# A change to a kernel

A Trainium2 kernel in raw Bass. Each change is traced through the code before it is run; then its result is given, and at the end why.

## The inputs

From the reference program:

~~~python
kernel_name = 'mk_metaformer_d2_conv_nchw256_c907f2'
~~~

The reference program's inputs, by name, type and shape:

~~~text
x: float32 [1, 256, 64, 64]
L0_conv_w_qkv: float32 [768, 256]
L0_conv_w_proj: float32 [256, 256]
L0_conv_temperature: float32 [8, 1, 1]
L0_ffn_router_w: float32 [8, 256]
L0_ffn_w1: float32 [8, 256, 256]
L0_ffn_b1: float32 [8, 256]
L0_ffn_w2: float32 [8, 256, 256]
L0_ffn_b2: float32 [8, 256]
L1_conv_theta_w: float32 [128, 256]
L1_conv_theta_b: float32 [128]
L1_conv_phi_w: float32 [128, 256]
L1_conv_phi_b: float32 [128]
L1_conv_g_w: float32 [128, 256]
L1_conv_g_b: float32 [128]
L1_conv_wz_w: float32 [256, 128]
L1_conv_wz_b: float32 [256]
L1_ffn_Wg: float32 [256, 8]
L1_ffn_bg: float32 [8]
L1_ffn_W1: float32 [8, 256, 1024]
L1_ffn_b1: float32 [8, 1024]
L1_ffn_W2: float32 [8, 1024, 256]
L1_ffn_b2: float32 [8, 256]
~~~

## The kernel

This version passes the check below. Parts that the changes do not touch are left out, as marked.

~~~python
from contextlib import ExitStack
import concourse.bass as bass
from concourse import mybir
F32 = mybir.dt.float32
F16 = mybir.dt.float16
BF16 = mybir.dt.bfloat16
I32 = mybir.dt.int32
ACT = mybir.ActivationFunctionType
ALU = mybir.AluOpType
AX = mybir.AxisListType
ds = bass.ds
P = 128
D = 256
KB = D // P
HW = 64
S = HW * HW
NT = S // P
GT = 4
NG = NT // GT
HEADS = 8
# ... lines 21 to 24 left out
W_SCALE = 64.0
QK_SCALE = 64.0
# ... lines 27 to 29 left out
VN = 2 * DH + 1
# ... lines 31 to 34 left out
CHUNK = 512
# ... lines 36 to 42 left out
def semaphore(nc, name):
# ... lines 44 to 71 left out
        sb = lambda name, shape, dt=F32: ctx.enter_context(nc.sbuf_tensor("qkv_" + name, shape, dt))
        ps = lambda name, shape: ctx.enter_context(nc.psum_tensor("qkv_" + name, shape, F32))
        sem = lambda name: semaphore(nc, "qkv_" + name)
# ... lines 75 to 78 left out
        mv = sb("mv", [P, NT, 2])
        sd = sb("sd", [P, NT])
        rstd = sb("rstd", [P, NT])
        rstd_w = sb("rstd_w", [P, NT])
        eps = sb("eps", [P, 1])
# ... lines 84 to 105 left out
        rooted = sem("rooted")
        scaled = sem("scaled")
# ... lines 108 to 113 left out
        step = sem("step")
# ... lines 115 to 200 left out
            def scales(g):
                c = slice(g * GT, (g + 1) * GT)
                dve.wait_ge(rooted, g + 1)
                dve.reciprocal(rstd[:, c], sd[:, c]).then_inc(scaled, 1)
                dve.wait_ge(scaled, 2 * g + 1)
                dve.tensor_scalar(rstd_w[:, c], rstd[:, c], 1.0 / W_SCALE, None, ALU.mult).then_inc(scaled, 1)
# ... lines 207 to 325 left out
        sb = lambda name, shape, dt: ctx.enter_context(nc.sbuf_tensor(name, shape, dt))
        ps = lambda name, shape, dt=F32: ctx.enter_context(nc.psum_tensor(name, shape, dt))
        sem = lambda name: semaphore(nc, name)
        GC = GROUP * CHUNK
        ZROWS = E_N * REGION // (HEADS * NCH * P)
        def high(p):
            return p[:, :].bitcast(BF16).rearrange("p (n two) -> p n two", two=2)[:, :, 1]
# ... lines 333 to 339 left out
        shift = sb("shift", [P, HEADS], F32)
        warm = sb("warm", [P, 1], F32)
# ... lines 342 to 504 left out
            def low(c, g):
                dve.wait_ge(prob_ready, c * NGRP + g + 1)
                p, l = prob[g % PBUF], plow[g % PBUF]
                n = CHUNK * (GROUP - 1 if g in FULL else GROUP)
                dve.tensor_tensor(l[:, 0:n], p[:, 0:n], high(p)[:, 0:n], ALU.subtract).then_inc(low_ready, 1)
# ... lines 510 to 592 left out
E_N = 8
TOP = 2
ET = P
REGION = S
MAXT = (TOP * S + E_N * (ET - 1)) // ET
SROWS = E_N * REGION + P
NR = 4
RW = D + 1 + NR
SPARE = TOP * S
YROWS = SPARE + 2 * NR * P
BIG = 1e30
G = 8
NGR = NT // G
RING = 2 * G
def turn_and_split_weights(nc, name, weights, ident32):
    N = len(weights)
    ctx = ExitStack()
    with ctx:
        sb = lambda n, shape, dt: ctx.enter_context(nc.sbuf_tensor(name + n, shape, dt))
        wn = [sb(f"wn{i}", [P, rows // P, cols], F32) for i, (_, rows, cols, _, _) in enumerate(weights)]
        wt = [sb(f"wt{i}", [P, cols // P, rows], F32) for i, (_, rows, cols, _, _) in enumerate(weights)]
        pt = [ctx.enter_context(nc.psum_tensor(name + f"pt{i}", [P, 512], F32)) for i in range(N)]
        w_in = [semaphore(nc, name + f"w_in{i}") for i in range(N)]
        turned = semaphore(nc, name + "turned")
        scaled = semaphore(nc, name + "scaled")
# ... lines 618 to 646 left out
def project_attention(nc, x_dram, w_dram, aout, ident32, tok, stats):
    ctx = ExitStack()
    with ctx:
        sb = lambda name, shape, dt: ctx.enter_context(nc.sbuf_tensor(name, shape, dt))
        ps = lambda name, shape: ctx.enter_context(nc.psum_tensor(name, shape, F32))
        sem = lambda name: semaphore(nc, name)
# ... lines 653 to 667 left out
        summed = sem("pj_summed")
# ... lines 669 to 690 left out
        def _(dve):
# ... lines 692 to 696 left out
            with dve.Fori(0, NG // 2) as it:
                for u in range(2 * GT):
# ... lines 699 to 702 left out
                    dve.scalar_tensor_tensor(out=t, in0=pp[u % 2][:, 0:D], scalar=1.0 / W_SCALE, in1=t,
                                             op0=ALU.mult, op1=ALU.add).then_inc(summed, 1)
                    dve.wait_ge(summed, tile + 3)
                    dve.bn_stats(stats[:, ds(tile, 1), :].squeeze(1), t)
        @block.tensor
        def _(pe):
            pe.sem_inc(x_turned, 2 * GT)
            pe.wait_ge(al_ready, AQ)
            with pe.Fori(0, NG // 2) as it:
                for u in range(2):
                    pe.wait_ge(x_in[u], it * 16 + 16)
                    for t in range(GT):
                        i = u * GT + t
                        tile = it * (2 * GT) + i
                        pe.wait_ge(summed, tile + 1)
# ... lines 718 to 728 left out
def make_routing_constants(nc, below, ones, steps, first, tile_no, tok2, base):
    made = semaphore(nc, "rc_set")
    with nc.sbuf_tensor("rc_regions", [P, E_N], F32) as regions, nc.Block() as block:
        @block.gpsimd
        def _(pool):
            pool.memset(ones[:, :], 1.0).then_inc(made, 1)
# ... lines 735 to 741 left out
            pool.iota(steps[:, :], pattern=[[ET, S // ET]], base=0, channel_multiplier=0,
                      allow_small_or_imprecise_dtypes=True).then_inc(made, 1)
            pool.iota(first[:, :], pattern=[[-1, E_N]], base=E_N, channel_multiplier=0,
                      allow_small_or_imprecise_dtypes=True).then_inc(made, 1)
            pool.iota(tile_no[:, :], pattern=[[1, MAXT]], base=0, channel_multiplier=0,
                      allow_small_or_imprecise_dtypes=True).then_inc(made, 1)
# ... lines 748 to 755 stand in the diff
    ctx = ExitStack()
    with ctx:
        sb = lambda n, shape, dt=F32: ctx.enter_context(nc.sbuf_tensor(name + n, shape, dt))
        ps = lambda n, shape, dt=F32: ctx.enter_context(nc.psum_tensor(name + n, shape, dt))
        sem = lambda n: semaphore(nc, name + n)
        A = [P, G, E_N]
# ... lines 762 to 769 stand in the diff
        b1n = sb("b1n", [E_N * NF, P])
        xn = [sb(f"xn{u}", [P, D]) for u in range(NX)]
        xt = [sb(f"xt{u}", [P, 2 * KB, P], F16) for u in range(2)]
        rows = sb("rows", [P, RING, RW])
        halves = rows[:, :, :].bitcast(F16)
        tails = rows[:, :, D:RW]
# ... lines 776 to 790 stand in the diff
        tiles = sb("tiles", [P, E_N])
        past = sb("past", [P, MAXT, E_N])
        owner = sb("owner", [P, MAXT])
        begin = sb("begin", [P, MAXT])
# ... lines 795 to 801 stand in the diff
        gate_in = sem("gate_in")
        gate_step = sem("gate_step")
# ... lines 804 to 811 stand in the diff
        hi_ready = sem("hi_ready")
# ... lines 813 to 817 left out
        step = sem("step")
        exped = sem("exped")
# ... lines 820 to 822 left out
        sent = [sem(f"sent{i}") for i in range(RING)]
# ... lines 824 to 828 left out
        for e in range(E_N):
            kn = WC // F if F < WC else 1
            for k in range(0, KB if w1_dram is not None else 0, kn):
                parts.append((w1_dram[e].rearrange("(k p) f -> p k f", p=P)[:, k:k + kn, :], w1[:, e, 0, k:k + kn, :],
                              w1[:, e, 1, k:k + kn, :], F))
            nn = WC // D
            for n in range(0, NF, nn):
                parts.append((w2_dram[e].rearrange("(n p) d -> p n d", p=P)[:, n:n + nn, :], w2[:, 0, e, n:n + nn, :],
                              w2[:, 1, e, n:n + nn, :], D))
        NP = len(parts)
# ... lines 839 to 846 stand in the diff
                src = gate_dram.rearrange("e (k p) -> p k e", p=P) if gate_by_expert else \
                    gate_dram.rearrange("(k p) e -> p k e", p=P)
                for k in range(KB):
                    sp.dma_start(gate[:, k, :], src[:, k, :]).then_inc(gate_in, 16)
            if gate_bias_dram is not None:
                sp.dma_start(bias[:, :], gate_bias_dram.partition_broadcast(P)).then_inc(gate_in, 16)
            sp.dma_start(b1n[:, :], b1_dram.rearrange("e (n p) -> (e n) p", p=P)).then_inc(b_in, 16)
            for i, (src, hi, lo, width) in enumerate(parts):
# ... lines 855 to 868 stand in the diff
            def link(ins):
                nonlocal n
                n += 1
                ins.then_inc(step, 1)
                dve.wait_ge(step, n)
                return n
            per_tile = lambda x: x.unsqueeze(2).broadcast_to(A)
            per_expert = lambda x: x[:, :].unsqueeze(1).broadcast_to(A)
            both = lambda x: x.unsqueeze(1).broadcast_to([P, TOP, G, E_N])
            def prepare(t):
                row = halves[:, t % RING, :]
                dve.wait_ge(xn_ready, t + 1)
# ... lines 881 to 888 stand in the diff
                src, hi, lo, width = parts[i]
# ... lines 890 to 947 stand in the diff
                link(dve.tensor_reduce(place[:, :, :], prod[:, :, :, :], AX.X, ALU.add))
                if g >= 2:
# ... lines 950 to 955 stand in the diff
                OV = [P, E_N, S // ET]
                link(dve.tensor_tensor(over[:, :, :], cnt[:, :].unsqueeze(2).broadcast_to(OV),
                                       steps[:, :].unsqueeze(1).broadcast_to(OV), ALU.is_gt))
                link(dve.tensor_reduce(tiles[:, :], over[:, :, :], AX.X, ALU.add))
                link(dve.tensor_copy(stops[0][:, :], tiles[:, :]))
                b, d = 0, 1
                while d < E_N:
                    dve.tensor_copy(stops[1 - b][:, 0:d], stops[b][:, 0:d])
                    link(dve.tensor_tensor(stops[1 - b][:, d:E_N], stops[b][:, d:E_N], stops[b][:, 0:E_N - d], ALU.add))
                    b, d = 1 - b, 2 * d
                OW = [P, MAXT, E_N]
                link(dve.tensor_tensor(past[:, :, :], tile_no[:, :].unsqueeze(2).broadcast_to(OW),
                                       stops[b][:, :].unsqueeze(1).broadcast_to(OW), ALU.is_ge))
                link(dve.tensor_reduce(owner[:, :], past[:, :, :], AX.X, ALU.add))
                link(dve.tensor_tensor(past[:, :, :], past[:, :, :], tiles[:, :].unsqueeze(1).broadcast_to(OW), ALU.mult))
                link(dve.tensor_reduce(begin[:, :], past[:, :, :], AX.X, ALU.add))
                dve.tensor_scalar(tile_expert[:, :], owner[:, :], float(E_N - 1), None, ALU.min)
                dve.tensor_scalar(tile_code[:, :], owner[:, :], -1.0, float(E_N), ALU.mult, ALU.add)
                link(dve.tensor_tensor(begin[:, :], tile_no[:, :], begin[:, :], ALU.subtract))
                link(dve.tensor_scalar(begin[:, :], begin[:, :], float(ET), None, ALU.mult))
                link(dve.scalar_tensor_tensor(out=begin[:, :], in0=owner[:, :], scalar=float(REGION), in1=begin[:, :],
                                              op0=ALU.mult, op1=ALU.add))
# ... lines 978 to 991 stand in the diff
                link(dve.tensor_scalar(bias[:, :], bias[:, :], W_SCALE, None, ALU.mult))
            dve.wait_ge(gate_step, 1)
            dve.tensor_copy(gates[:, :, 0:E_N], gate[:, :, :]).then_inc(gate_step, 1)
# ... lines 995 to 1000 stand in the diff
                    dve.wait_ge(b_turned, 1)
# ... lines 1002 to 1013 stand in the diff
        def _(act):
            def normed(t):
                if t >= NX:
                    act.wait_ge(kept, t - NX + 1)
                act.activation(xn[t % NX][:, :], tok[:, t, :], ACT.Identity, bias=shift[:, t:t + 1],
                               scale=rstd[:, t:t + 1]).then_inc(xn_ready, 1)
            def take(t):
# ... lines 1021 to 1023 left out
                act.activation(xt[t % 2][:, :, :], px[t % 2][:, :, :], ACT.Copy).then_inc(xt_ready, 1)
            def high(i):
# ... lines 1026 to 1056 stand in the diff
                pe.wait_ge(kept, t + 1)
                if t >= 2:
                    pe.wait_ge(xt_ready, t - 1)
                for q in range(2 * KB):
                    last = pe.transpose(px[t % 2][:, q, :], halves[:, t % RING, q * P:(q + 1) * P], ident16[:, :])
                last.then_inc(turned, 1)
            def mult(t):
# ... lines 1064 to 1080 stand in the diff
                          ).then_inc(ranked, 1)
            pe.wait_ge(b_in, 16)
            pe.transpose(pb[:, 0:E_N * NF], b1n[:, :], ident32[0:E_N * NF, 0:E_N * NF]).then_inc(b_turned, 1)
# ... lines 1084 to 1092 left out
            pe.wait_ge(step, marks[NGR - 1, "seen"])
            pe.matmul(pt[:, 0:E_N], ones[:, :], seen[NGR % 2][:, :], start=True, stop=True).then_inc(totalled, 1)
        @block.gpsimd
        def _(pool):
            for t in range(NT):
                pool.wait_ge(slots_ready, t // G + 1)
                for i in range(TOP):
                    to = bass.IndirectOffsetOnAxis(ap=slots[t // G % 2][:, i, t % G:t % G + 1], axis=0)
                    pool.indirect_dma_start(out=sorted_dram, out_offset=to, in_=rows[:, t % RING, :], in_offset=None
# ... lines 1102 to 1108 stand in the diff
    NX = NY = NR if NF < 4 else 2
    U = 2 * NR
    ctx = ExitStack()
    with ctx:
        sb = lambda n, shape, dt: ctx.enter_context(nc.sbuf_tensor(name + n, shape, dt))
# ... lines 1114 to 1121 stand in the diff
        w1c = [sb(f"w1c{u}", [P, 2, KB, F], F16) for u in range(2)]
        dest = [sb(f"dest{u}", [P, 1], I32) for u in range(U)]
        hf = [sb(f"hf{u}", [P, 2, ET], F32) for u in range(4)]
        hh = [sb(f"hh{u}", [P, NF, ET], F16) for u in range(2)]
        hl = [sb(f"hl{u}", [P, NF, ET], F16) for u in range(2)]
        yo = [sb(f"yo{u}", [P, D], F32) for u in range(NY)]
# ... lines 1128 to 1134 stand in the diff
        aimed = sem("aimed")
        w1_ready = sem("w1_ready")
# ... lines 1137 to 1139 left out
        hl_ready = sem("hl_ready")
        y_ready = sem("y_ready")
# ... lines 1142 to 1148 stand in the diff
        compared = sem("compared")
        y_shared = sem("y_shared")
# ... lines 1151 to 1167 left out
        def _(sp):
            reg = sp.alloc_register(name + "sp_row")
            def load(i, u):
# ... lines 1171 to 1174 left out
                sp.dma_start(xr[u % NX][:, :], sorted_dram[ds(row, P), :]).then_inc(x_in[u % NX], 16)
# ... lines 1176 to 1182 left out
        def _(pe):
            reg = pe.alloc_register(name + "pe_expert")
            def turn(i, u, it):
                pe.wait_ge(x_in[u % NX], uses(it, u, NX) * 16 + 16)
# ... lines 1187 to 1190 left out
            def first(i, u):
# ... lines 1192 to 1205 left out
            def second(i, u):
                e = expert_of(pe, reg, i)
                pe.wait_ge(y_shared if summed else y_taken, i + 1)
                to = py[u % 2][:, 0:D]
# ... lines 1210 to 1224 left out
            pe.sem_inc(turned, NX)
# ... lines 1226 to 1230 left out
        def _(act):
            def take_x(i, u):
                act.wait_ge(turned, i + 1 + NX)
                act.activation(xT[u % 2][:, :, :], px[u % 2][:, :, :], ACT.Copy).then_inc(xt_ready, 1)
            def gelus(i, u):
                act.wait_ge(aimed, i + 1 + NX)
                for j in range(NQ):
# ... lines 1238 to 1240 left out
                    for h in range(2):
                        f = 2 * j + h
                        last = act.activation(hf[b][:, h, :], ph[b][:, h * ET:(h + 1) * ET], ACT.Gelu,
                                              bias=b1c[u % NR][:, f:f + 1], scale=1.0 / W_SCALE)
# ... lines 1245 to 1250 left out
            def step(i, u, it, left):
                if left > 1:
                    take_x(i + 2, u + 2)
                if left > 0:
# ... lines 1255 to 1262 stand in the diff
            take_x(0, 0)
            take_x(1, 1)
# ... lines 1265 to 1267 left out
        def _(dve):
            reg = dve.alloc_register(name + "dve_expert")
            y_reg = dve.alloc_register(name + "dve_y_expert")
            def aim(i, u, it):
# ... lines 1272 to 1274 left out
                dve.tensor_copy(w1c[u % 2][:, :, :, :], w1[:, ds(e, 1)].squeeze(1)).then_inc(w1_ready, 1)
                dve.wait_ge(x_in[u % NX], uses(it, u, NX) * 16 + 16)
                tail = xr[u % NX][:, D:RW]
                dve.tensor_copy(b1c[u % NR][:, :], b1t[:, ds(e, 1), :].squeeze(1))
                if summed:
                    dve.scalar_tensor_tensor(out=is_first[u % 2][:, :], in0=tail[:, 0:1], scalar=tile_code[:, ds(i, 1)],
                                             in1=tail[:, 3:4], op0=ALU.is_equal, op1=ALU.mult).then_inc(compared, 1)
                    dve.tensor_copy(dest[u % U][:, :], tail[:, 1:2])
                    dve.wait_ge(compared, i + 1)
                    dve.tensor_tensor(share[u % U][:, :], is_first[u % 2][:, :], tail[:, 2:3], ALU.add).then_inc(aimed, 1)
# ... lines 1285 to 1288 left out
            def halve(i, u):
                dve.wait_ge(y_ready, i + 1)
                for j in range(NQ + 1):
# ... lines 1292 to 1295 left out
                    if j:
                        k = j - 1
                        dve.wait_ge(hh_ready, i * NQ + k + 1)
                        dve.tensor_tensor(hl[u % 2][:, 2 * k:2 * k + 2, :], hf[(u * NQ + k) % 4][:, :, :],
                                          hh[u % 2][:, 2 * k:2 * k + 2, :], ALU.subtract).then_inc(hl_ready, 1)
            def rows_out(i, u, it):
# ... lines 1302 to 1304 left out
                if summed:
                    dve.wait_ge(y_shared, i + 3)
                    dve.scalar_tensor_tensor(out=yo[u % NY][:, :], in0=b2t[:, ds(e, 1), :].squeeze(1),
                                             scalar=share[u % U][:, 0:1], in1=shared[u % 2][:, :], op0=ALU.mult,
                                             op1=ALU.add).then_inc(y_taken, 1)
# ... lines 1310 to 1319 left out
                rows_out(i, u, it)
            dve.sem_inc(y_taken, 2)
# ... lines 1322 to 1331 stand in the diff
            pipelined(dve, step)
        @block.gpsimd
        def _(pool):
            def step(i, u, it, left):
                pool.wait_ge(aimed, i + 1 + NX)
# ... lines 1337 to 1341 left out
                to = bass.IndirectOffsetOnAxis(ap=dest[u % U][:, 0:1], axis=0)
                pool.indirect_dma_start(out=y_dram, out_offset=to, in_=yo[u % NY][:, :], in_offset=None,
                                        compute_op=ALU.add if summed else ALU.bypass).then_inc(y_out[u % NY], 16)
# ... lines 1345 to 1347 left out
def store_sums(nc, name, sums_dram, ident32, out_dram):
# ... lines 1349 to 1351 left out
    with ExitStack() as ctx:
        got = ctx.enter_context(nc.sbuf_tensor(name + "got", [P, NT, D], F32))
        outc = ctx.enter_context(nc.sbuf_tensor(name + "outc", [P, KB, S], F32))
        pt = [ctx.enter_context(nc.psum_tensor(f"{name}pt{u}", [P, KB, 2 * P], F32)) for u in range(NB)]
# ... lines 1356 to 1390 left out
        def _(act):
            for n in range(0, PAIRS, 2):
                act.wait_ge(turned, n + 1)
                act.activation(outc[:, :, pair(n)], pt[n % NB][:, :, :], ACT.Copy).then_inc(taken[0], 1)
        @block.vector
        def _(dve):
# ... lines 1397 to 1403 stand in the diff
        tile_expert = sb2("tile_expert", [P, MAXT], I32)
        tile_row = sb2("tile_row", [P, MAXT], I32)
        tile_code = sb2("tile_code", [P, MAXT])
# ... lines 1407 to 1417 stand in the diff
MT = M_KEYS // P
C1 = 128
R1 = S // C1
def layer1_start(nc, tok, shares, y_dram, theta_w, phi_w, g_w, wz_w, tb_dram, pb_dram, gb_dram, ident32, wh, wl,
                 qh, ql, kh, kl, gh, gl):
    NB = 3
    NXN = 4
# ... lines 1425 to 1428 left out
    with ctx:
        sb = lambda n, shape, dt=F32: ctx.enter_context(nc.sbuf_tensor("ls_" + n, shape, dt))
        ps = lambda n, shape: ctx.enter_context(nc.psum_tensor("ls_" + n, shape, F32))
        sem = lambda n: semaphore(nc, "ls_" + n)
# ... lines 1433 to 1438 left out
        ones = sb("ones", [1, CHUNK], F16)
        eps = sb("eps", [P, 1])
        stats = sb("stats", [P, NT, 6])
        mv = sb("mv", [P, NT, 2])
        sd = sb("sd", [P, NT])
        rstd = sb("rstd", [P, NT])
        rstd1 = sb("rstd1", [P, NT])
        shift = sb("shift", [P, NT])
        xn = [sb(f"xn{u}", [P, D]) for u in range(NXN)]
# ... lines 1448 to 1466 left out
        rooted = sem("rooted")
        scaled = sem("scaled")
        xn_ready = sem("xn_ready")
# ... lines 1470 to 1497 left out
        def _(act):
# ... lines 1499 to 1502 left out
            def normed(t):
                if t >= NXN:
                    act.wait_ge(turned, t - NXN + 1)
                act.activation(xn[t % NXN][:, :], tok[:, t, :], ACT.Identity, bias=shift[:, t:t + 1],
                               scale=rstd[:, t:t + 1]).then_inc(xn_ready, 1)
                act.activation(tok[:, t, :], tok[:, t, :], ACT.Identity, bias=shift[:, t:t + 1],
                               scale=rstd1[:, t:t + 1])
            def high(t):
                q = t // GT
                act.wait_ge(turned, t + 1)
                if q >= 2 and t % GT == 0:
                    act.wait_ge(th_ready, q - 1)
                act.activation(of_tile(xh[q % 2], t % GT), pt[t % NPT], ACT.Copy).then_inc(xh_ready, 1)
# ... lines 1516 to 1576 left out
            def scales(q):
                c = slice(q * GT, (q + 1) * GT)
                dve.wait_ge(rooted, q + 1)
                dve.reciprocal(rstd[:, c], sd[:, c]).then_inc(scaled, 1)
                dve.wait_ge(scaled, 3 * q + 1)
                dve.scalar_tensor_tensor(out=shift[:, c], in0=mv[:, c, 0], scalar=-1.0, in1=rstd[:, c], op0=ALU.mult,
                                         op1=ALU.mult).then_inc(scaled, 1)
                dve.tensor_scalar(rstd1[:, c], rstd[:, c], 1.0, None, ALU.add).then_inc(scaled, 1)
# ... lines 1585 to 1694 left out
def nonlocal_attention(nc, qh, ql, kh, kl, gh, gl, zw, zb_dram, ident32, tok, stats, w1_dram, w1):
    ctx = ExitStack()
    with ctx:
        sb = lambda n, shape, dt=F32: ctx.enter_context(nc.sbuf_tensor("na_" + n, shape, dt))
        ps = lambda n, shape: ctx.enter_context(nc.psum_tensor("na_" + n, shape, F32))
        sem = lambda n: semaphore(nc, "na_" + n)
# ... lines 1701 to 1710 left out
        WF = KB * D * 2
        staged = [sb(f"staged{j}", [P, WF]) for j in range(KB)]
        scaled = [sb(f"scaled{h}", [P, WF // 2]) for h in range(2)]
# ... lines 1714 to 1736 left out
        U = 4
# ... lines 1738 to 1807 left out
            def high(r, u):
                act.wait_ge(t_ready, r + 3)
                act.wait_ge(o_ready, r + 1)
                act.activation(pth[u % 2][:, :], turned[:, :], ACT.Copy).then_inc(hi_ready, 1)
# ... lines 1812 to 1836 left out
            def low(r, u):
                dve.wait_ge(hi_ready, r + 1)
                dve.tensor_tensor(ptl[u % 2][:, :], turned[:, :], pth[u % 2][:, :], ALU.subtract).then_inc(lo_ready, 1)
# ... lines 1840 to 1872 left out
        def _(pool):
# ... lines 1874 to 1886 left out
            def bias(r):
# ... lines 1888 to 1916 left out
        sb = lambda name, shape, dt=F16: ctx.enter_context(nc.sbuf_tensor("l1_" + name, shape, dt))
# ... lines 1918 to 1924 left out
def build(nc, x, w_qkv, w_proj, temperature, router_w, w1_0, b1_0, w2_0, b2_0, theta_w, theta_b, phi_w, phi_b,
          g_w, g_b, wz_w, wz_b, gate_w, gate_b, w1_1, b1_1, w2_1, b2_1, out):
    IN_USE.clear()
    sorted_rows = [nc.dram_tensor(f"sorted_rows{i}", (SROWS, RW), F32, kind="Internal").ap() for i in range(2)]
    y_dram = nc.dram_tensor("expert_rows", (YROWS, D), F32, kind="Internal").ap()
    sums = nc.dram_tensor("token_sums", (SPARE + P, D), F32, kind="Internal").ap()
    ctx = ExitStack()
    with ctx:
        sb = lambda name, shape, dt: ctx.enter_context(nc.sbuf_tensor(name, shape, dt))
        ident32 = sb("ident32", [P, P], F32)
        ident16 = sb("ident16", [P, P], F16)
        below = sb("below", [P, P], F16)
        ones = sb("ones", [P, P], F16)
        steps = sb("steps", [P, S // ET], F32)
        first = sb("first", [P, E_N], F32)
        stats = sb("stats", [P, NT, 6], F32)
        tile_no = sb("tile_no", [P, MAXT], F32)
        tok2 = sb("tok2", [P, NT], F32)
        base = sb("base", [P, E_N], F16)
        consts = (below, ones, steps, first, tile_no, tok2, base)
        make_identities(nc, ident32, ident16)
        make_routing_constants(nc, *consts)
        tok = sb("tok", [P, NT, D], F32)
        image = tok[:, :, :].rearrange("p t c -> p (t c)").rearrange("p (k s) -> p k s", k=KB)
        with ExitStack() as c2:
            sb2 = lambda name, shape, dt: c2.enter_context(nc.sbuf_tensor(name, shape, dt))
            tau = sb2("tau", [P, HEADS], F32)
            qk = sb2("qk", [P, NT, HEADS, 4 * DH], F16)
            vs = sb2("vs", [P, NT, HEADS, VW], F16)
# ... lines 1954 to 1956 left out
            make_qkv(nc, x, w_qkv, temperature, ident32, ident16, image, wn, tau, qk, vs)
# ... lines 1958 to 1970 stand in the diff
        'L1_conv_g_b', 'L1_conv_wz_w', 'L1_conv_wz_b', 'L1_ffn_Wg', 'L1_ffn_bg', 'L1_ffn_W1', 'L1_ffn_b1', 'L1_ffn_W2',
# ... lines 1972 to 1991 left out
~~~

## The check

Each version is built for the chip and then run in the instruction-level simulator with its race detector on. The run must end, and the outputs must be finite and agree with the reference within bounds. A version can fail by a data race, a semaphore race, a deadlock, NaN or inf, wrong values, a read of memory that it has not written, or a refusal by the build. The simulator fills memory that was never written with NaN and refuses most reads of bytes that still belong to an earlier tile. The race detector takes semaphore waits and drains, with what follows from them, as order. Queue order serves between TensorE's matmuls and transposes, except in the row-tile case below; on another engine it does not order a compute instruction's write after an earlier compute instruction's read, whatever the distance. It also counts as data races, when nothing orders them, two engines on one PSUM bank and 32-partition quadrant, reads included; two matmuls from different row tiles of one tiling mode into one bank and quadrant; and two Pool instructions in which different Q7 cores both read or both write the same 16 partitions, the cores being counted from each operand's start partition. A wait on an engine's compute instruction covers its earlier compute instructions. Most reads of SBUF or PSUM bytes last written under another tensor's name are refused, padding included.

## Change 1, to the kernel above

~~~diff
--- before.py
+++ after.py
@@ -748,8 +748,8 @@
             pool.iota(tok2[:, :], pattern=[[TOP * P, NT]], base=0, channel_multiplier=TOP,
                       allow_small_or_imprecise_dtypes=True).then_inc(made, 1)
             pool.wait_ge(made, 8)
-def dispatch(nc, name, tok, stats, F, by_probs, add_norm, gate_dram, gate_by_expert, gate_bias_dram, w1_dram, b1_dram,
-             w2_dram, w1, w2, b1t, consts, weights, tile_expert, tile_row, tile_code, sorted_dram, sums_dram, ident16, ident32):
+def dispatch(nc, name, tok, stats, F, add_norm, gate_dram, gate_by_expert, gate_bias_dram, w1_dram, b1_dram,
+             w2_dram, b2_dram, w1, w2, b1t, b2t, consts, weights, tile_expert, tile_row, tile_code, sorted_dram, sums_dram, ident16, ident32):
     below, ones, steps, first, tile_no, tok2, base = consts
     NF = F // P
     NX = 4
@@ -762,8 +762,10 @@
         mv = sb("mv", [P, NT, 2])
         sd = sb("sd", [P, NT])
         rstd = sb("rstd", [P, NT])
+        rstd1 = sb("rstd1", [P, NT])
         shift = sb("shift", [P, NT])
         eps = sb("eps", [P, 1])
+        warm = sb("warm", [P, 1])
         gate = sb("gate", [P, KB, E_N])
         gates = sb("gates", [P, KB, 2 * E_N], F16)
         bias = sb("bias", [P, E_N])
@@ -776,15 +778,14 @@
         val = sb("val", A)
         tmp = sb("tmp", A)
         hot = sb("hot", [P, TOP, G, E_N])
-        mask = sb("mask", A, F16)
+        mask = sb("mask", [P, NT, E_N], F16)
         prod = sb("prod", [P, TOP, G, E_N])
-        r = sb("r", [P, G])
-        best = sb("best", [P, TOP, G])
+        r = sb("r", [P, NT])
+        best = sb("best", [P, TOP, NT])
         code = sb("code", [P, TOP, G])
         place = sb("place", [P, TOP, G])
         slots = [sb(f"slots{u}", [P, TOP, G], I32) for u in range(2)]
         seen = [sb(f"seen{u}", [P, E_N], F16) for u in range(2)]
-        more = sb("more", [P, E_N])
         cnt = sb("cnt", [P, E_N])
         over = sb("over", [P, E_N, S // ET])
         stops = [sb(f"stops{u}", [P, E_N]) for u in range(2)]
@@ -795,7 +796,7 @@
         WC = min(4 * D, KB * F)
         stg = [sb(f"stg{u}", [P, WC]) for u in range(3)]
         px = [ps(f"px{u}", [P, 2 * KB, P], F16) for u in range(2)]
-        pl = [ps(f"pl{u}", [P, G, 2 * E_N]) for u in range(2)]
+        pl = [ps(f"pl{u}", A) for u in range(2)]
         pr = ps("pr", [P, 512])
         pt = ps("pt", [P, 512])
         pb = ps("pb", [P, 512])
@@ -804,8 +805,12 @@
         eps_set = sem("eps_set")
         norm_step = sem("norm_step")
         rooted = sem("rooted")
+        scaled = sem("scaled")
         b_in = sem("b_in")
+        sums_first = sem("sums_first")
         sums_begun = sem("sums_begun")
+        b2_in = sem("b2_in")
+        gap_ready = sem("gap_ready")
         b_turned = sem("b_turned")
         b_taken = sem("b_taken")
         xn_ready = sem("xn_ready")
@@ -839,8 +844,9 @@
         wide = lambda i: stg[i % 3][:, :].rearrange("p (a b) -> p a b", b=parts[i][3])
         LEAD = 3
         route_after = {min(g * G + G - 1 + LEAD, NT - 1): g for g in range(NGR)}
-        early = NP * 5 // (4 * 8)
-        parts_before = [0] + [min(NP, early * (g + 1)) for g in range(NGR - 1)] + [NP]
+        spread = range(G + LEAD, NT - 2)
+        part_at = [spread[i * len(spread) // NP] for i in range(NP)]
+        parts_after = lambda t: [i for i in range(NP) if part_at[i] == t]
         @block.sync
         def _(sp):
             with nc.allow_non_contiguous_dma(reason="the gate's few weights"):
@@ -855,14 +861,24 @@
                 if i >= 3:
                     sp.wait_ge(w_split, i - 2)
                 sp.dma_start(wide(i), src).then_inc(w_in[i % 3], 16)
-                if sums_dram is not None and i % 2 and i // 2 < NT // 4:
-                    t = slice(i // 2 * 4, i // 2 * 4 + 4)
-                    sp.dma_start(sums_dram[0:S, :].rearrange("(t p) d -> p t d", p=P)[:, t, :], tok[:, t, :]
-                                 ).then_inc(sums_begun, 16)
+                if sums_dram is not None and i == 2:
+                    store = lambda t0, t1: sp.dma_start(
+                        sums_dram[0:S, :].rearrange("(t p) d -> p t d", p=P)[:, t0:t1, :], tok[:, t0:t1, :])
+                    store(0, E_N).then_inc(sums_first, 16)
+                    sp.dma_start(sums_dram[SPARE:SPARE + P, :], tok[:, 0, :]).then_inc(sums_first, 16)
+                    for t in range(E_N, NT, GT):
+                        store(t, t + GT).then_inc(sums_begun, 16)
+                if i == NP // 2:
+                    if sums_dram is not None:
+                        sp.wait_ge(xn_ready, E_N)
+                        sp.wait_ge(sums_first, 32)
+                    sp.dma_start(b2t.rearrange("p e d -> p (e d)"), b2_dram.rearrange("e d -> (e d)")
+                                 .partition_broadcast(P)).then_inc(b2_in, 16)
             if sums_dram is not None:
-                sp.dma_start(sums_dram[SPARE:SPARE + P, :], tok[:, 0, :]).then_inc(sums_begun, 16)
-                sp.wait_ge(sums_begun, 16 * (NT // 4 + 1))
+                sp.wait_ge(sums_begun, 16 * (NT - E_N) // GT)
+            sp.wait_ge(b2_in, 16)
         marks = {}
+        NORM_PARTS = (slice(0, G), slice(G, NT))
         @block.vector
         def _(dve):
             n = 0
@@ -881,8 +897,6 @@
                 if t >= RING:
                     dve.wait_ge(sent[t % RING], 16 * TOP * (t // RING))
                 dve.tensor_copy(row[:, 0:D], xn[t % NX][:, :]).then_inc(hi_ready, 1)
-                if add_norm:
-                    dve.tensor_tensor(tok[:, t, :], tok[:, t, :], xn[t % NX][:, :], ALU.add)
                 dve.wait_ge(hi_ready, t + 1)
                 dve.tensor_tensor(row[:, D:2 * D], xn[t % NX][:, :], row[:, 0:D], ALU.subtract).then_inc(kept, 1)
             def low(i):
@@ -890,58 +904,44 @@
                 dve.wait_ge(w_high, i + 1)
                 dve.scalar_tensor_tensor(out=lo, in0=wide(i), scalar=W_SCALE, in1=hi, op0=ALU.mult, op1=ALU.subtract
                                          ).then_inc(w_split, 1)
-            def choose(i):
-                link(dve.tensor_reduce(best[:, i, :], val[:, :, :], AX.X, ALU.max))
-                link(dve.tensor_tensor(tmp[:, :, :], val[:, :, :], per_tile(best[:, i, :]), ALU.is_equal))
+            def choose(i, of, t0):
+                link(dve.tensor_reduce(best[:, i, t0:t0 + G], of, AX.X, ALU.max))
+                link(dve.tensor_tensor(tmp[:, :, :], of, per_tile(best[:, i, t0:t0 + G]), ALU.is_equal))
                 link(dve.tensor_tensor(tmp[:, :, :], tmp[:, :, :], per_expert(first), ALU.mult))
                 link(dve.tensor_reduce(code[:, i, :], tmp[:, :, :], AX.X, ALU.max))
-                link(dve.tensor_tensor(hot[:, i, :, :], per_expert(first), per_tile(code[:, i, :]), ALU.is_equal))
+                return link(dve.tensor_tensor(hot[:, i, :, :], per_expert(first), per_tile(code[:, i, :]), ALU.is_equal))
             def route(g):
+                t0, s0 = g * G, g * G % RING
+                group = slice(t0, t0 + G)
                 dve.wait_ge(multiplied, G * (g + 1))
-                a, b = pl[g % 2][:, :, 0:E_N], pl[g % 2][:, :, E_N:2 * E_N]
-                link(dve.tensor_copy(tmp[:, :, :], b))
-                link(dve.tensor_tensor(val[:, :, :], a, tmp[:, :, :], ALU.add))
+                logits = pl[g % 2][:, :, :]
                 if gate_bias_dram is not None:
-                    link(dve.tensor_tensor(val[:, :, :], val[:, :, :], per_expert(bias), ALU.add))
-                if by_probs:
-                    link(dve.tensor_reduce(r[:, :], val[:, :, :], AX.X, ALU.max))
-                    marks[g, "shifted"] = link(dve.tensor_tensor(val[:, :, :], val[:, :, :], per_tile(r[:, :]),
-                                                                 ALU.subtract))
-                    dve.wait_ge(exped, g + 1)
-                    link(dve.tensor_reduce(r[:, :], val[:, :, :], AX.X, ALU.add))
-                    link(dve.reciprocal(r[:, :], r[:, :]))
-                    link(dve.tensor_tensor(val[:, :, :], val[:, :, :], per_tile(r[:, :]), ALU.mult))
-                choose(0)
-                link(dve.scalar_tensor_tensor(out=val[:, :, :], in0=hot[:, 0, :, :], scalar=-BIG, in1=val[:, :, :],
+                    link(dve.tensor_tensor(val[:, :, :], logits, per_expert(bias), ALU.add))
+                    logits = val[:, :, :]
+                choose(0, logits, t0)
+                link(dve.scalar_tensor_tensor(out=val[:, :, :], in0=hot[:, 0, :, :], scalar=-BIG, in1=logits,
                                               op0=ALU.mult, op1=ALU.add))
-                choose(1)
-                marks[g, "mask"] = link(dve.tensor_tensor(mask[:, :, :], hot[:, 0, :, :], hot[:, 1, :, :], ALU.add))
-                t0, s0 = g * G, g * G % RING
-                w = [weights[i][:, t0:t0 + G] for i in range(TOP)]
-                if by_probs:
-                    link(dve.tensor_tensor(r[:, :], best[:, 0, :], best[:, 1, :], ALU.add))
-                    link(dve.tensor_scalar(r[:, :], r[:, :], 1e-12, None, ALU.max))
-                    link(dve.reciprocal(r[:, :], r[:, :]))
-                    dve.tensor_tensor(w[0], best[:, 0, :], r[:, :], ALU.mult)
-                    dve.tensor_tensor(w[1], best[:, 1, :], r[:, :], ALU.mult)
-                else:
-                    marks[g, "gap"] = link(dve.tensor_tensor(r[:, :], best[:, 1, :], best[:, 0, :], ALU.subtract))
+                choose(1, val[:, :, :], t0)
+                marks[g, "mask"] = link(dve.tensor_tensor(mask[:, group, :], hot[:, 0, :, :], hot[:, 1, :, :], ALU.add))
+                if sums_dram is not None:
+                    dve.tensor_tensor(r[:, group], best[:, 1, group], best[:, 0, group], ALU.subtract).then_inc(gap_ready, 1)
+                with nc.allow_low_precision(reason="counts up to NT are whole in float16"):
+                    marks[g, "seen"] = link(dve.tensor_reduce(seen[1 - g % 2][:, :], mask[:, 0:t0 + G, :]
+                                                              .rearrange("p t e -> p e t"), AX.X, ALU.add))
                 dve.tensor_copy(tails[:, s0:s0 + G, 0], code[:, 0, :])
                 if sums_dram is None:
                     dve.tensor_copy(tails[:, s0:s0 + G, 1:1 + NR],
-                                    tok2[:, t0:t0 + G].unsqueeze(2).broadcast_to([P, G, NR]))
+                                    tok2[:, group].unsqueeze(2).broadcast_to([P, G, NR]))
                 else:
                     link(dve.tensor_scalar(tails[:, s0:s0 + G, 1:1 + NR],
-                                           tok2[:, t0:t0 + G].unsqueeze(2).broadcast_to([P, G, NR]), 1.0 / TOP, None,
+                                           tok2[:, group].unsqueeze(2).broadcast_to([P, G, NR]), 1.0 / TOP, None,
                                            ALU.mult))
-                link(dve.tensor_reduce(more[:, :], mask[:, :, :].rearrange("p t e -> p e t"), AX.X, ALU.add))
-                marks[g, "seen"] = link(dve.tensor_tensor(seen[1 - g % 2][:, :], seen[g % 2][:, :], more[:, :], ALU.add))
-                if sums_dram is not None:
+                    w = weights[0][:, group]
                     dve.wait_ge(exped, g + 1)
-                    link(dve.tensor_scalar(w[0], r[:, :], 1.0, W_SCALE, ALU.add, ALU.mult))
-                    link(dve.reciprocal(w[0], w[0]))
-                    link(dve.tensor_tensor(tails[:, s0:s0 + G, 2], w[0], r[:, :], ALU.mult))
-                    link(dve.tensor_tensor(tails[:, s0:s0 + G, 3], w[0], tails[:, s0:s0 + G, 2], ALU.subtract))
+                    link(dve.tensor_scalar(w, r[:, group], 1.0, W_SCALE, ALU.add, ALU.mult))
+                    link(dve.reciprocal(w, w))
+                    link(dve.tensor_tensor(tails[:, s0:s0 + G, 2], w, r[:, group], ALU.mult))
+                    link(dve.tensor_tensor(tails[:, s0:s0 + G, 3], w, tails[:, s0:s0 + G, 2], ALU.subtract))
                 dve.wait_ge(ranked, g + 1)
                 link(dve.tensor_tensor(prod[:, :, :, :], both(pr[:, 0:G * E_N].rearrange("p (t e) -> p t e", e=E_N)),
                                        hot[:, :, :, :], ALU.mult))
@@ -950,6 +950,12 @@
                     for t in range(t0 - RING, t0 - RING + G):
                         dve.wait_ge(sent[t % RING], 16 * TOP * (t // RING + 1))
                 dve.tensor_copy(slots[g % 2][:, :, :], place[:, :, :]).then_inc(slots_ready, 1)
+            def all_shares():
+                dve.tensor_tensor(r[:, :], best[:, 1, :], best[:, 0, :], ALU.subtract).then_inc(gap_ready, 1)
+                dve.wait_ge(exped, 1)
+                link(dve.tensor_scalar(weights[0][:, :], r[:, :], 1.0, None, ALU.add))
+                link(dve.reciprocal(weights[0][:, :], weights[0][:, :]))
+                link(dve.tensor_tensor(weights[1][:, :], weights[0][:, :], r[:, :], ALU.mult))
             def tables():
                 dve.wait_ge(totalled, 1)
                 link(dve.tensor_copy(cnt[:, :], pt[:, 0:E_N]))
@@ -978,14 +984,20 @@
                 link(dve.tensor_scalar(tile_row[:, :], begin[:, :], float(E_N * REGION), None, ALU.min))
             dve.memset(eps[:, :], LN_T_EPS).then_inc(eps_set, 1)
             link(dve.memset(seen[0][:, :], 0.0))
-            for t in range(NT):
-                last = dve.bn_aggr(mv[:, t, :], stats[:, t, :])
-            last.then_inc(norm_step, 1)
-            dve.wait_ge(rooted, 1)
-            dve.reciprocal(rstd[:, :], sd[:, :]).then_inc(norm_step, 1)
-            dve.wait_ge(norm_step, 2)
-            dve.scalar_tensor_tensor(out=shift[:, :], in0=mv[:, :, 0], scalar=-1.0, in1=rstd[:, :], op0=ALU.mult,
-                                     op1=ALU.mult).then_inc(norm_step, 1)
+            def aggregate(c):
+                for t in range(c.start, c.stop):
+                    last = dve.bn_aggr(mv[:, t, :], stats[:, t, :])
+                last.then_inc(norm_step, 1)
+            def scales(n, c):
+                dve.wait_ge(rooted, n + 1)
+                link(dve.reciprocal(rstd[:, c], sd[:, c]))
+                if add_norm:
+                    dve.tensor_scalar(rstd1[:, c], rstd[:, c], 1.0, None, ALU.add)
+                dve.scalar_tensor_tensor(out=shift[:, c], in0=mv[:, c, 0], scalar=-1.0, in1=rstd[:, c], op0=ALU.mult,
+                                         op1=ALU.mult).then_inc(scaled, 1)
+            for c in NORM_PARTS:
+                aggregate(c)
+            scales(0, NORM_PARTS[0])
             dve.wait_ge(gate_in, 16 * (KB + (gate_bias_dram is not None)))
             dve.tensor_scalar(gate[:, :, :], gate[:, :, :], W_SCALE, None, ALU.mult).then_inc(gate_step, 1)
             if gate_bias_dram is not None:
@@ -995,6 +1007,7 @@
             dve.wait_ge(gate_step, 2)
             dve.tensor_tensor(gates[:, :, E_N:2 * E_N], gate[:, :, :], gates[:, :, 0:E_N], ALU.subtract
                               ).then_inc(gate_step, 1)
+            scales(1, NORM_PARTS[1])
             for t in range(NT):
                 prepare(t)
                 if t == 1:
@@ -1002,12 +1015,12 @@
                     dve.tensor_copy(b1t[:, :, :], pb[:, 0:E_N * NF].rearrange("p (e n) -> p e n", n=NF)
                                     ).then_inc(b_taken, 1)
                 if t in route_after:
-                    g = route_after[t]
-                    route(g)
-                    if g == NGR - 1:
-                        tables()
-                    for i in range(parts_before[g], parts_before[g + 1]):
-                        low(i)
+                    route(route_after[t])
+                for i in parts_after(t):
+                    low(i)
+            tables()
+            if sums_dram is None:
+                all_shares()
             dve.wait_ge(w_split, NP)
             dve.wait_ge(b_taken, 1)
         @block.scalar
@@ -1026,31 +1039,42 @@
                 act.wait_ge(w_in[i % 3], 16 * (i // 3 + 1))
                 act.activation(parts[i][1], wide(i), ACT.Copy, scale=W_SCALE).then_inc(w_high, 1)
             def weigh(g):
-                if by_probs:
-                    act.wait_ge(step, marks[g, "shifted"])
-                    act.activation(val[:, :, :], val[:, :, :], ACT.Exp, scale=1.0 / W_SCALE).then_inc(exped, 1)
-                else:
-                    act.wait_ge(step, marks[g, "gap"])
-                    act.activation(r[:, :], r[:, :], ACT.Exp, scale=1.0 / W_SCALE).then_inc(exped, 1)
+                c = slice(g * G, (g + 1) * G) if sums_dram is not None else slice(0, NT)
+                act.wait_ge(gap_ready, g + 1)
+                act.activation(r[:, c], r[:, c], ACT.Exp, scale=1.0 / W_SCALE).then_inc(exped, 1)
+            def add_normed(t):
+                act.activation(tok[:, t, :], tok[:, t, :], ACT.Identity, bias=shift[:, t:t + 1], scale=rstd1[:, t:t + 1])
             act.wait_ge(eps_set, 1)
-            act.wait_ge(norm_step, 1)
-            act.activation(sd[:, :], mv[:, :, 1], ACT.Sqrt, bias=eps[:, 0:1]).then_inc(rooted, 1)
-            act.wait_ge(norm_step, 3)
+            act.activation(warm[:, :], eps[:, :], ACT.Sqrt)
+            for n, c in enumerate(NORM_PARTS):
+                act.wait_ge(norm_step, n + 1)
+                act.activation(sd[:, c], mv[:, c, 1], ACT.Sqrt, bias=eps[:, 0:1]).then_inc(rooted, 1)
+            act.wait_ge(scaled, 1)
             normed(0)
             normed(1)
             for t in range(NT):
                 if t + 2 < NT:
+                    if t + 2 == G:
+                        act.wait_ge(scaled, 2)
                     normed(t + 2)
                 take(t)
-                if t + 1 in route_after and t + 1 < NT - 1:
-                    g = route_after[t + 1]
-                    weigh(g)
-                    for i in range(parts_before[g], parts_before[g + 1]):
-                        high(i)
-            g = route_after[NT - 1]
-            weigh(g)
-            for i in range(parts_before[g], parts_before[g + 1]):
-                high(i)
+                if t == 2:
+                    act.activation(warm[:, :], eps[:, :], ACT.Exp)
+                if add_norm and t >= G:
+                    add_normed(t - G)
+                for i in parts_after(t):
+                    high(i)
+                if t + 1 in route_after and t + 1 < NT - 1 and sums_dram is not None:
+                    weigh(route_after[t + 1])
+            if sums_dram is not None:
+                weigh(NGR - 1)
+                act.wait_ge(b2_in, 16)
+                act.activation(b2t, b2t, ACT.Copy, scale=W_SCALE)
+            if add_norm:
+                for t in range(NT - G, NT):
+                    add_normed(t)
+            if sums_dram is None:
+                weigh(0)
         @block.tensor
         def _(pe):
             def turn(t):
@@ -1064,17 +1088,18 @@
                 pe.wait_ge(xt_ready, t + 1)
                 if t % G == 0 and t >= 2 * G:
                     pe.wait_ge(slots_ready, t // G - 1)
-                for q in range(2 * KB):
-                    last = pe.matmul(pl[t // G % 2][:, t % G, :], xt[t % 2][:, q, :], gates[:, q % KB, :],
-                                     start=(q == 0), stop=(q == 2 * KB - 1))
+                for n in range(4 * KB):
+                    q, e0 = n // 2, n % 2 * E_N
+                    last = pe.matmul(pl[t // G % 2][:, t % G, :], xt[t % 2][:, q, :], gates[:, q % KB, e0:e0 + E_N],
+                                     start=(n == 0), stop=(n == 4 * KB - 1))
                 last.then_inc(multiplied, 1)
             def rank(g):
                 pe.wait_ge(step, marks[g, "mask"])
                 every = lambda x, k: x.unsqueeze(1).broadcast_to([P, k, E_N])
                 to = lambda t: pr[:, t * E_N:G * E_N].rearrange("p (t e) -> p t e", e=E_N)
-                pe.matmul(to(0), below[:, :], mask[:, :, :], start=True, stop=False, skip_group_check=True)
+                pe.matmul(to(0), below[:, :], mask[:, g * G:(g + 1) * G, :], start=True, stop=False, skip_group_check=True)
                 for t in range(G - 1):
-                    pe.matmul(to(t + 1), ones[:, :], every(mask[:, t, :], G - 1 - t), start=False, stop=False,
+                    pe.matmul(to(t + 1), ones[:, :], every(mask[:, g * G + t, :], G - 1 - t), start=False, stop=False,
                               skip_group_check=True)
                 pe.matmul(to(0), ones[:, :], every(seen[g % 2][:, :], G), start=False, stop=False, skip_group_check=True)
                 pe.matmul(to(0), ones[:, :], every(base[:, :], G), start=False, stop=True, skip_group_check=True
@@ -1102,7 +1127,7 @@
                                             ).then_inc(sent[t % RING], 16)
             for s in range(RING):
                 pool.wait_ge(sent[s], 16 * TOP * (NT // RING))
-def experts(nc, name, F, w1, w2, b1t, b2_dram, sorted_dram, y_dram, tile_expert, tile_row, tile_code, room,
+def experts(nc, name, F, w1, w2, b1t, b2t, sorted_dram, y_dram, tile_expert, tile_row, tile_code, summed,
             ident16):
     NF = F // P
     NQ = NF // 2
@@ -1114,8 +1139,7 @@
         ps = lambda n, shape, dt=F32: ctx.enter_context(nc.psum_tensor(name + n, shape, dt))
         sem = lambda n: semaphore(nc, name + n)
         w2h, w2l = w2[:, 0], w2[:, 1]
-        summed = room is not None
-        b2t = room[:, 0:E_N, :] if summed else sb("b2t", [P, E_N, D], F32)
+        warm = sb("warm", [P, 1], F32)
         xr = [sb(f"xr{u}", [P, RW], F32) for u in range(NX)]
         xT = [sb(f"xT{u}", [P, 2 * KB, ET], F16) for u in range(2)]
         b1c = [sb(f"b1c{u}", [P, NF], F32) for u in range(NR)]
@@ -1128,7 +1152,6 @@
         px = [ps(f"px{u}", [P, 2 * KB, ET], F16) for u in range(2)]
         ph = [ps(f"ph{u}", [P, 512]) for u in range(4)]
         py = [ps(f"py{u}", [P, 512]) for u in range(2)]
-        b2_in = sem("b2_in")
         x_in = [sem(f"x_in{u}") for u in range(NX)]
         turned = sem("turned")
         xt_ready = sem("xt_ready")
@@ -1142,7 +1165,6 @@
         y_taken = sem("y_taken")
         y_out = [sem(f"y_out{u}") for u in range(NY)]
         sending = sem("sending")
-        b2_scaled = sem("b2_scaled")
         is_first = [sb(f"is_first{u}", [P, 1], F32) for u in range(2)]
         share = [sb(f"share{u}", [P, 1], F32) for u in range(U)]
         shared = [sb(f"shared{u}", [P, D], F32) for u in range(2)] if summed else None
@@ -1255,8 +1277,7 @@
                     gelus(i + 1, u + 1)
                 if summed:
                     share_rows(i, u)
-            act.dma_start(b2t[:, :, :].rearrange("p e d -> p (e d)"), b2_dram.rearrange("e d -> (e d)")
-                          .partition_broadcast(P)).then_inc(b2_in, 16)
+            act.activation(warm[:, :], ident16[:, 0:1], ACT.Gelu)
             act.sem_inc(act_ready, 4)
             act.sem_inc(y_shared, 2)
             act.sem_inc(xt_ready, 2)
@@ -1322,10 +1343,6 @@
             dve.sem_inc(y_ready, 2)
             dve.sem_inc(hl_ready, 4)
             dve.sem_inc(aimed, NX)
-            dve.wait_ge(b2_in, 16)
-            if summed:
-                dve.tensor_scalar(b2t[:, :, :], b2t[:, :, :], W_SCALE, None, ALU.mult).then_inc(b2_scaled, 1)
-                dve.wait_ge(b2_scaled, 1)
             aim(0, 0, 0)
             aim(1, 1, 0)
             halve(0, 0)
@@ -1397,7 +1414,7 @@
             for n in range(1, PAIRS, 2):
                 dve.wait_ge(turned, n + 1)
                 dve.tensor_copy(outc[:, :, pair(n)], pt[n % NB][:, :, :]).then_inc(taken[1], 1)
-def moe(nc, name, tok, weights, w1_split, F, by_probs, gate, gate_by_expert, gate_bias, w1, b1, w2, b2, sorted_dram, y_dram,
+def moe(nc, name, tok, weights, w1_split, F, gate, gate_by_expert, gate_bias, w1, b1, w2, b2, sorted_dram, y_dram,
         ident16, ident32, consts, add_norm, stats, out_dram):
     with ExitStack() as c2:
         sb2 = lambda n, shape, dt=F32: c2.enter_context(nc.sbuf_tensor(name + n, shape, dt))
@@ -1407,11 +1424,12 @@
         w1_halves = sb2("w1", [P, E_N, 2, KB, F], F16) if w1_split is None else w1_split
         w2_halves = sb2("w2", [P, 2, E_N, F // P, D], F16)
         b1t = sb2("b1t", [P, E_N, F // P])
-        dispatch(nc, name + "d", tok, stats, F, by_probs, add_norm, gate, gate_by_expert, gate_bias,
-                 w1 if w1_split is None else None, b1, w2, w1_halves, w2_halves, b1t, consts, weights, tile_expert,
+        b2t = sb2("b2t", [P, E_N, D])[:, :, :] if out_dram is None else tok[:, 0:E_N, :]
+        dispatch(nc, name + "d", tok, stats, F, add_norm, gate, gate_by_expert, gate_bias,
+                 w1 if w1_split is None else None, b1, w2, b2, w1_halves, w2_halves, b1t, b2t, consts, weights, tile_expert,
                  tile_row, tile_code, sorted_dram, y_dram if out_dram is not None else None, ident16, ident32)
-        experts(nc, name + "e", F, w1_halves, w2_halves, b1t, b2, sorted_dram, y_dram, tile_expert, tile_row,
-                tile_code, tok if out_dram is not None else None, ident16)
+        experts(nc, name + "e", F, w1_halves, w2_halves, b1t, b2t, sorted_dram, y_dram, tile_expert, tile_row,
+                tile_code, out_dram is not None, ident16)
     if out_dram is not None:
         store_sums(nc, name + "c", y_dram, ident32, out_dram)
 M_KEYS = S // 4
@@ -1958,13 +1976,13 @@
             attention(nc, qk, vs, tau, ident16, image, sorted_rows)
         project_attention(nc, x, w_proj, image, ident32, tok, stats)
         shares = [sb(f"share{i}", [P, NT], F32) for i in range(TOP)]
-        moe(nc, "m0", tok, shares, None, D, True, router_w, True, None, w1_0, b1_0, w2_0, b2_0, sorted_rows[0], y_dram, ident16,
+        moe(nc, "m0", tok, shares, None, D, router_w, True, None, w1_0, b1_0, w2_0, b2_0, sorted_rows[0], y_dram, ident16,
             ident32, consts, True, stats, None)
         clear_semaphores(nc)
         m1w1 = sb("m1w1", [P, E_N, 2, KB, 4 * D], F16)
         layer1_attention(nc, tok, shares, y_dram, stats, theta_w, theta_b, phi_w, phi_b, g_w, g_b, wz_w, wz_b, ident32,
                          w1_1, m1w1)
-        moe(nc, "m1", tok, shares, m1w1, 4 * D, False, gate_w, False, gate_b, w1_1, b1_1, w2_1, b2_1, sorted_rows[1], sums, ident16,
+        moe(nc, "m1", tok, shares, m1w1, 4 * D, gate_w, False, gate_b, w1_1, b1_1, w2_1, b2_1, sorted_rows[1], sums, ident16,
             ident32, consts, False, stats, out)
 _INS = ['x', 'L0_conv_w_qkv', 'L0_conv_w_proj', 'L0_conv_temperature', 'L0_ffn_router_w', 'L0_ffn_w1', 'L0_ffn_b1',
         'L0_ffn_w2', 'L0_ffn_b2', 'L1_conv_theta_w', 'L1_conv_theta_b', 'L1_conv_phi_w', 'L1_conv_phi_b', 'L1_conv_g_w',
~~~

### Trace

1. The hunks in order.
 - `dispatch` loses `by_probs` and gains `b2_dram`, `b2t`.
 - SBUF: `rstd1`, `warm` are new. `mask` is [P,NT,E_N], `r` is [P,NT], `best` is [P,TOP,NT], and `more` goes.
 - PSUM: `pl` shrinks to [P,G,E_N].
 - Semaphores `scaled`, `sums_first`, `b2_in`, `gap_ready` are added.
 - Weight parts are spread by `part_at`.
 - Sync: the `sums` stores are regrouped and the b2 load moves here.
 - Vector: the `tok` add goes, `choose`/`route` are rewritten, and `all_shares`, `aggregate`, `scales` are added.
 - Scalar: `weigh`, `add_normed`, the warm activations and b2 scaling.
 - Tensor: eight matmuls per tile, and `mask` indexed by group.
 - `experts` drops its b2 load and waits and gains `warm`. `moe` and its calls are rewired.

2. Arguments. The `dispatch` call passes gate, flag, bias, w1, b1, w2, b2, halves, `b1t, b2t, consts`, in the order of the def. `experts` gets `b2t` and then `out_dram is not None` as `summed`. Both `moe` calls drop one boolean. They match.

3. SBUF, with m1 as the large case. Outer tensors: constants and `stats` 2636, `shares` 256, `tok` 32768, `m1w1` 65536, giving 101196. `moe` adds tables 852, `w2` 65536, `b1t` 256, giving 167840; `b2t` is a view of `tok`. `dispatch`: norm tensors and gates 936, `b1n` 512, `xn` 4096, `xt` 2048, `rows` 16704, routing tensors from `val` to `stops` 3840, `tiles`/`past`/`owner`/`begin` 2872, `stg` 12288, giving 43296. The total is 211136 bytes against the about 208 KiB that the Trainium skill's SBUF page leaves after the descriptor scratch. About 1.8 KB remains. Rounding small tensors to 32 bytes costs a few hundred bytes at most. It fits. In m0 the added 8 KiB of `b2t` sits beside halves of only 16 KiB each.

4. Parts and deadlock. NP is 16 in both layers (m0: 8+8; m1: 2 per expert). `spread` is 11..29, length 19, so `part_at` runs 11, 12, 13, 14, ... to 28. `high(i)` needs load i, which needs `w_split` i-2, that is `low(i-3)`, at least three tiles earlier. At t=17 Scalar does `high`, then `weigh(1)` waiting `gap_ready` 2. Vector raises that in `route(1)` at t=18, after `prepare(18)`, which needs `normed(18)`, issued by Scalar at t=16. `multiplied` 16 needs `take(15)`, already past. For t=9/10 the same holds: `normed(10)` goes out at t=8. The last `weigh(3)` follows Scalar's loop, and route(3) is at t=31 with all parts done by 28. The placement of `rank` in the PE loop is left out, but `route_after` is unchanged. No cycle appears.

5. Does `sp.wait_ge(xn_ready, E_N)` block loads that Scalar needs first? The wait is at i=8. `normed(7)` is issued at t=5, before any `high`, and the gate loads precede the loop. It is always met.

6. b2 over `tok[:, 0:8]` in m1. Readers are `normed(0..7)`, covered by `xn_ready` 8, and the stores of tiles 0..7 and of `tok[:, 0, :]`, both counted on `sums_first` to 32. Remaining stores start at tile 8. `add_norm` is False, so no other reader exists. Their final wait is 16*24//4 = 96, six stores of 16. Scaling on Scalar waits `b2_in` 16; m0 is left unscaled, as the removed `if summed` had it. `experts` reads `b2t` in a later block, and its removed waits covered only its own load and scaling.

7. Norm halves. `aggregate` makes `norm_step` 1 then 2, both before Vector waits. Scalar's two Sqrt make `rooted` 1, 2 before it waits on `scaled`. `scales(0)` orders `rstd` by `link`, writes `rstd1`, then `shift` increments `scaled`; that wait covers `rstd1`. `normed(8)` has `act.wait_ge(scaled, 2)` at t+2 == G. The second write to `warm` comes after `scaled` 1, which depends on `rooted` 1, later than the first warm write on that queue.

8. `add_normed` writes `tok` after `normed` read it on the same engine, where queue order does not serve. At t=8 it writes tile 0. `normed(10)` waited `kept` 7, and `kept` 7 follows `xn_ready` 7, so tiles 0..6 are covered; a middle trip, t=20, writes tile 12 with tiles up to 18 covered. For tiles 24..31 after the loop: `normed(31)` waited `kept` 28, covering tiles 0..27. Tiles 28..31 need `take`, whose wait is left out. `px` holds what PE made from `kept` t+1, so a `turned` wait there would cover them. The one visible sign is `take` reading `px`, which `turn` writes on another engine; without a wait in `take` the unchanged kernel would itself race. Value: tok*(rstd+1)+shift equals tok+xn.

9. `mult`: eight matmuls, n=0 starts and n=7 stops. Halves e0=0 and 8 add into the same eight columns, giving the sum formerly made on Vector. `start` clears the bank's bits but not its data, and earlier tiles in the bank are closed. Shrinking `pl` raises a question of shared banks: if tensors were packed, the two 1 KiB `px` would share a bank while PE turns one and Scalar reads the other, which the detector would report in the unchanged version. So tensors take whole banks, seven in all.

10. `route` operands. In m0 `logits` is PSUM: the reduce, the `is_equal` and `scalar_tensor_tensor` each take one PSUM input, the other being SBUF. The PSUM page's limit of one holds. PE re-enters `pl[g % 2]` at t=16 only after `slots_ready` 1, past all these reads.

11. `seen`: the reduce over `mask[:, 0:t0+G]` writes whole counts up to 32 in F16, under `allow_low_precision`. Its target `seen[1 - g % 2]` was read by `rank(g-1)`, and Vector waited `ranked` g in route(g-1). The final PE read is `seen[0]`, written at g=3. `mask` groups are disjoint. `code` is read by the unlinked tail copy, but the next `link` after `ranked` covers it before the next `choose`.

12. Shares. m1: the gap increments `gap_ready`, Scalar's Exp takes r in place, and Vector waits `exped` g+1. m0: `all_shares` raises `gap_ready` 1; Scalar reaches `weigh(0)` after its loop with nothing left to wait for. 1/(1+e) and e/(1+e) equal the two renormalised top probabilities; the order by logits equals the order by probabilities.

13. Weighing. No fault is found. The riskiest new access is the b2 load over `tok[:, 0:8]`, closed by `sp.wait_ge(xn_ready, E_N)` with `sp.wait_ge(sums_first, 32)`. Residual doubt lies in the tight SBUF total and in the hidden wait of `take`. The forecast is that the version should pass.

Verdict before the run: it passes the check (chance of passing: 85 in 100).

### Result

The version passed the check. It also gave the right result on a Trainium2 chip.

## Why change 1 passed

A near version deadlocked:

~~~text
DeadlockException: Deadlock detected!
simulate(): machine quiescent with 9 timeline(s) still parked — deadlock:
  Core 0: DVE waits for ACT, ACT waits for DVE.
  The program has branches, so an instruction said to be still to come may never run.
  Core 0: DVE is stuck at I-12153 (TensorScalarPtr, kernel.py:905): m1dw_high (Sem190) is 12 and must be >= 13. ACT I-12510 (Activation, kernel.py:1040) would add 1, but comes 1 instruction after I-12508, where ACT is stuck; 3 more instructions would add to it.
[cut]
~~~

From that version to this one:

~~~diff
--- before.py
+++ after.py
@@ -1063,8 +1063,8 @@
                 if add_norm and t >= G:
                     add_normed(t - G)
+                for i in parts_after(t):
+                    high(i)
                 if t + 1 in route_after and t + 1 < NT - 1 and sums_dram is not None:
                     weigh(route_after[t + 1])
-                for i in parts_after(t):
-                    high(i)
             if sums_dram is not None:
                 weigh(NGR - 1)
~~~

The riskiest place is Scalar's loop body, where `high(i)` and `weigh` serve Vector at neighbouring tiles. In m1 NP is 16 and `spread` is 11..29, so `part_at` is 11–16, 18–22 and 24–28. `weigh` runs in the loop at t=9, 17 and 25 (`t + 1 in route_after`), and of these only t=25 has a part, i=12.

Vector at t=25 runs `low(12)`, which waits `dve.wait_ge(w_high, i + 1)`, that is 13. Only at t=26 does it run `route(2)`, which raises `gap_ready` to 3. Scalar's `weigh(2)` waits for that 3. Here `for i in parts_after(t): high(i)` stands before `weigh(route_after[t + 1])`, so the thirteenth increment is issued before that wait.

The near version swaps the two, and its message fits: `m1dw_high` is 12 and must be >= 13, while ACT I-12510 would add 1 but lies after I-12508, where ACT is stuck. The message does not print which wait holds ACT, but it says that ACT waits for DVE. All that Scalar issues before `weigh(2)` on that trip is the same in the version that passed, so the wait is `weigh(2)`'s. The three later increments are parts 13, 14 and 15. m0 has `sums_dram` None, so no `weigh` runs in its loop.

The rule comes from the code and the message: an in-order engine must issue what its peer awaits before waiting on that peer's later step.

The trace in hindsight. The forecast was right. Step 4 decided it: it set Scalar's order, `high` before `weigh`, against Vector's tile order, but on the wrong trip.

Step 4 is false in "At t=17 Scalar does `high`, then `weigh(1)`": `part_at` goes from 16 (i=5) to 18 (i=6), so t=17 has no part. The trip where the order matters is t=25, with i=12 and `weigh(2)`, which the trace did not run; nor did it name the wait of `low` on `w_high`.

Step 8 rested on the left-out lines of `take`, step 9 inferred whole banks, and step 3 guessed the rounding of a total that recounts to 211136. The pass settles that the build found space and that no race was reported.

To carry over. When work is spread over the trips of two engines' loops, compute the trips on which a part and a cross-engine wait coincide, and check there that the engine issues what its peer awaits before waiting on that peer's later step.
